# A change to a kernel

A Trainium2 kernel in raw Bass. Each change is traced through the code before it is run; then its result is given, and at the end why.

## The inputs

From the reference program:

~~~python
kernel_name = 'mk_cond_resid_d4_seqx_r8_8ac655'
~~~

The reference program's inputs, by name, type and shape:

~~~text
x: float32 [8, 128, 512]
condB_coeff: float32 [8]
itok_B_0_2: int32 [8]
itok_B_14_62: int32 [8]
itok_B_3_7: int32 [8]
mask_Bx4096x4096_ik1: int32 [8, 512, 512]
L0_cond_W: float32 [512, 512]
L0_cond_b: float32 [512]
L1_cond_W: float32 [512, 512]
L1_cond_lora_A: float32 [5, 512, 32]
L1_cond_lora_B_w: float32 [512, 32]
L2_cond_W: float32 [512, 512]
L2_cond_b: float32 [512]
L2_cond_lora_A: float32 [64, 512, 16]
L2_cond_lora_B: float32 [64, 512, 16]
L3_cond_A: float32 [8, 512, 16]
L3_cond_B: float32 [8, 16, 512]
~~~

## The kernel

This version passes the check below.

~~~python
from contextlib import ExitStack
import concourse.bass as bass
from concourse import mybir
P = 128
F32 = mybir.dt.float32
F32R = mybir.dt.float32r
I32 = mybir.dt.int32
ALU = mybir.AluOpType
ACT = mybir.ActivationFunctionType
def lora_stack_kernel(nc, x, coeff, idx1, idx2, idx3, mask, w0, b0, w1, a1, b1, w2, b2, a2, bm2, a3, bm3, consts, out):
    B, S, D = x.shape
    C = D // P
    NPAIR = B // 2
    R1 = a1.shape[2]
    R2 = a2.shape[2]
    R3 = bm3.shape[1]
    Q = 4
    SCALE1, SCALE2 = 0.5, 2.0
    W2B = 2 * S
    assert S == P and R1 * Q == P and 2 * R2 * Q == P and 2 * R3 * Q == P
    groups = [("x", 0), ("x", 1)] + [("w0", c) for c in range(C)] + [("w1", c) for c in range(C)]
    groups += [("x1", 0), ("b1", 0), ("x1", 1)]
    for p in range(NPAIR):
        more = p + 1 < NPAIR
        fill1 = [[("x", 2 * p + 2)] * more, [("b2", p)], [("a3", p)], [("b3", p)]]
        fill2 = [[("x1", 2 * p + 2)] * more, [("x", 2 * p + 3)] * more, [], []]
        for o in range(C):
            groups += fill1[o] + [("w2", o)] * (p == 0)
        for o in range(C):
            groups += fill2[o]
        groups += [("x1", 2 * p + 3)] * more
    number = {g: n for n, g in enumerate(groups)}
    split_number = {g: n for n, g in enumerate([g for g in groups if g[0] != "w0"])}
    low_number = {(layer, p): 3 * p + layer - 1 for p in range(NPAIR) for layer in (1, 2, 3)}
    raws = [("w", 0), ("m", 0), ("w", 1), ("m", 1), ("w", 2)] + [("m", b) for b in range(2, B)]
    RAW = 4
    raw_number = {g: n for n, g in enumerate(raws)}
    with ExitStack() as ctx:
        def sb(name, shape, dt=F32):
            return ctx.enter_context(nc.sbuf_tensor(name, shape, dt))
        def ps(name, shape):
            return ctx.enter_context(nc.psum_tensor(name, shape, F32))
        def sem(name):
            return ctx.enter_context(nc.semaphore(name))
        const_sb = sb("const_sb", [P, P + W2B])
        ident = const_sb[:, 0:P]
        pairmask = const_sb[:, P:P + W2B]
        ident_r = sb("ident_r", [P, P], F32R)
        idx_sb = sb("idx_sb", [1, 3 * B], I32)
        coeff_sb = sb("coeff_sb", [P, B])
        coeff2 = sb("coeff2", [P, B])
        ncoeff = sb("ncoeff", [P, B])
        xsum = sb("xsum", [P, B])
        b0_sb = sb("b0_sb", [P, D])
        b2_sb = sb("b2_sb", [P, C])
        junk = sb("junk", [P, D], mybir.dt.bfloat16)
        raw = [sb(f"raw{i}", [P, C, D]) for i in range(RAW)]
        x_in = [sb(f"x_in{i}", [P, 2, D]) for i in range(2)]
        a1_in = sb("a1_in", [P, C, 4, R1])
        a2_in = sb("a2_in", [P, C, 4, R2])
        bm2_in = sb("bm2_in", [P, C, 4, R2])
        a3_in = sb("a3_in", [P, C, 4, R3])
        bm3_in = sb("bm3_in", [2 * R3, 2, D])
        b1_in = sb("b1_in", [P, C, R1])
        turn_b = sb("turn_b", [P, C, Q, 2 * R2])
        turn_a = sb("turn_a", [P, C, Q, 2 * R3])
        w0t = sb("w0t", [P, C, D])
        w1t = [sb(f"w1t_{s}", [P, C, D], F32R) for s in ("hi", "lo")]
        w2t = [sb(f"w2t_{s}", [P, C, D], F32R) for s in ("hi", "lo")]
        e_sum_sb = sb("e_sum_sb", [P, C, D])
        e_hi_sb = [sb(f"e_hi{i}", [P, C, D], F32R) for i in range(2)]
        e_lo_sb = [sb(f"e_lo{i}", [P, C, D], F32R) for i in range(2)]
        xt = [[sb(f"xt{i}_{s}", [P, C, S], F32R) for s in ("hi", "lo")] for i in range(2)]
        x1_sb = [sb(f"x1_{i}", [P, D]) for i in range(2)]
        x1t = [sb(f"x1t_{s}", [P, C, W2B], F32R) for s in ("hi", "lo")]
        x2t = [sb(f"x2t_{s}", [P, C, W2B], F32R) for s in ("hi", "lo")]
        x3t = [sb(f"x3t_{s}", [P, C, W2B], F32R) for s in ("hi", "lo")]
        a1_st = sb("a1_st", [P, C, 2, Q, R1], F32R)
        a2_st = sb("a2_st", [P, C, Q, 2 * R2], F32R)
        b3_st = sb("b3_st", [P, C, Q, 2 * R3], F32R)
        b1_st = sb("b1_st", [P, D], F32R)
        b2_st = sb("b2_st", [P, D], F32R)
        a3_st = sb("a3_st", [P, D], F32R)
        low_sb = sb("low_sb", [P, W2B], F32R)
        out_sb = [sb(f"out_sb{i}", [P, D]) for i in range(2)]
        ps_a = [ps(f"ps_a{i}", [P, D]) for i in range(2)]
        ps_t = [ps(f"ps_t{i}", [P, C, P]) for i in range(2)]
        ps_l = [ps(f"ps_l{i}", [P, D])[:, 0:W2B] for i in range(2)]
        ps_low = ps("ps_low", [P, D])
        ps_o = ps("ps_o", [P, D])
        const_in = sem("const_in")
        coeff_in = sem("coeff_in")
        bias_in = sem("bias_in")
        idx_in = sem("idx_in")
        raw_in = [sem(f"raw_in{i}") for i in range(RAW)]
        x_arrived = [sem(f"x_arrived{i}") for i in range(2)]
        b1_arrived = sem("b1_arrived")
        picked = [sem(f"picked{p}") for p in range(NPAIR)]
        diag0_added = sem("diag0_added")
        diag_added = sem("diag_added")
        ident_ready = sem("ident_ready")
        coeff_ready = sem("coeff_ready")
        staged = sem("staged")
        a1_hi = sem("a1_hi")
        a2_hi = sem("a2_hi")
        a1_done = sem("a1_done")
        a2_done = sem("a2_done")
        xsum_done = sem("xsum_done")
        tr_ready = sem("tr_ready")
        tr_hi = sem("tr_hi")
        tr_done = sem("tr_done")
        e_sum = sem("e_sum")
        e_hi = sem("e_hi")
        e_lo = [sem("e_lo_dve"), sem("e_lo_pool")]
        a_ready = sem("a_ready")
        x1_done = sem("x1_done")
        low_ready = sem("low_ready")
        low_hi = sem("low_hi")
        low_done = sem("low_done")
        l_ready = sem("l_ready")
        l_hi = sem("l_hi")
        l_done = sem("l_done")
        o_ready = sem("o_ready")
        o_done = sem("o_done")
        out_sent = [sem(f"out_sent{i}") for i in range(2)]
        block = ctx.enter_context(nc.Block())
        @block.sync
        def _(sp):
            def load_raw(kind, n):
                i = raw_number[kind, n]
                if i >= RAW:
                    was, m = raws[i - RAW]
                    if was == "m":
                        sp.wait_ge(e_sum, 2 * m + 2)
                    else:
                        sp.wait_ge(tr_ready, number[f"w{m}", C - 1] + 1)
                if kind == "w":
                    src, dst = (w0, w1, w2)[n], raw[i % RAW][:, :, :]
                else:
                    src, dst = mask[n], raw[i % RAW][:, :, :].bitcast(I32)
                sp.dma_start(dst, src.rearrange("(c p) n -> p c n", p=P)).then_inc(raw_in[i % RAW], 16)
            def load_x(p):
                if p >= 2:
                    sp.wait_ge(tr_ready, number["x", 2 * p - 3] + 1)
                    sp.wait_ge(xsum_done, 2 * p - 2)
                sp.dma_start(x_in[p % 2][:, :, :],
                             x[2 * p:2 * p + 2].rearrange("b s d -> s b d")).then_inc(x_arrived[p % 2], 16)
            def pick(p):
                if p >= 2:
                    sp.wait_ge(tr_ready, number["b3", p - 2] + 1)
                    sp.wait_ge(staged, 2 * p - 1)
                    sp.wait_ge(a1_done, 2 * p - 2)
                    sp.wait_ge(a2_done, p - 1)
                for b in (2 * p, 2 * p + 1):
                    def index(k, n):
                        return sp.value_load(idx_sb[0:1, k * B + b:k * B + b + 1], min_val=0, max_val=n - 1)
                    i1 = index(0, a1.shape[0])
                    sp.dma_start(a1_in[:, :, b % 4, :],
                                 a1[bass.ds(i1, 1)].rearrange("l (c p) r -> p (l c) r", p=P)).then_inc(picked[p], 16)
                    i2 = index(1, a2.shape[0])
                    sp.dma_start(a2_in[:, :, b % 4, :],
                                 a2[bass.ds(i2, 1)].rearrange("l (c p) r -> p (l c) r", p=P)).then_inc(picked[p], 16)
                    sp.dma_start(bm2_in[:, :, b % 4, :],
                                 bm2[bass.ds(i2, 1)].rearrange("l (p c) r -> p (l c) r", p=P)).then_inc(picked[p], 16)
                    i3 = index(2, a3.shape[0])
                    sp.dma_start(a3_in[:, :, b % 4, :],
                                 a3[bass.ds(i3, 1)].rearrange("l (p c) r -> p (l c) r", p=P)).then_inc(picked[p], 16)
                    sp.dma_start(bm3_in[R3 * (b % 2):R3 * (b % 2) + R3, p % 2, :],
                                 bm3[bass.ds(i3, 1)].rearrange("l r i -> (l r) i")).then_inc(picked[p], 16)
            sp.dma_start(const_sb[:, :], consts).then_inc(const_in, 16)
            load_x(0)
            load_raw("w", 0)
            load_raw("m", 0)
            for k, src in enumerate((idx1, idx2, idx3)):
                sp.dma_start(idx_sb[0:1, k * B:(k + 1) * B], src.rearrange("(a n) -> a n", a=1)).then_inc(idx_in, 16)
            load_raw("w", 1)
            load_raw("m", 1)
            sp.dma_start(b1_in[:, :, :], b1.rearrange("(p c) r -> p c r", p=P)).then_inc(b1_arrived, 16)
            sp.wait_ge(idx_in, 48)
            pick(0)
            load_raw("w", 2)
            load_x(1)
            load_raw("m", 2)
            pick(1)
            load_raw("m", 3)
            for p in range(NPAIR):
                if p + 2 < NPAIR:
                    load_x(p + 2)
                    load_raw("m", 2 * p + 4)
                    pick(p + 2)
                    load_raw("m", 2 * p + 5)
                for b in (2 * p, 2 * p + 1):
                    sp.wait_ge(o_done, b + 1)
                    sp.dma_start(out[b], out_sb[b % 2][:, :]).then_inc(out_sent[b % 2], 16)
            for i in range(2):
                sp.wait_ge(out_sent[i], 16 * NPAIR)
        @block.gpsimd
        def _(pool):
            def diagonal(k):
                i = raw_number["w", k]
                pool.wait_ge(raw_in[i % RAW], 16 * (i // RAW + 1))
                for c in range(C):
                    d = raw[i % RAW][:, c, c * P:(c + 1) * P]
                    last = nc.gpsimd.tensor_tensor(d, d, ident, ALU.add)
                last.then_inc(diag_added, 1)
            def e_rest(b):
                pool.wait_ge(e_hi, 2 * b + 2)
                part = slice(C // 2, C)
                nc.gpsimd.tensor_tensor(e_lo_sb[b % 2][:, part, :], e_sum_sb[:, part, :],
                                        e_hi_sb[b % 2][:, part, :].bitcast(F32), ALU.subtract).then_inc(e_lo[1], 1)
            def a1_rest(p):
                for b in range(2):
                    pool.wait_ge(a1_hi, 2 * p + b + 1)
                    nc.gpsimd.tensor_tensor(a1_st[:, :, b, Q - 1, :], a1_in[:, :, p % 2 * 2 + b, :],
                                            a1_st[:, :, b, 0, :].bitcast(F32), ALU.subtract).then_inc(a1_done, 1)
            def a2_rest(p):
                pool.wait_ge(a2_hi, p + 1)
                src = a2_in[:, :, p % 2 * 2:p % 2 * 2 + 2, :].rearrange("p c b r -> p c (b r)")
                nc.gpsimd.tensor_tensor(a2_st[:, :, Q - 1, :], src, a2_st[:, :, 0, :].bitcast(F32),
                                        ALU.subtract).then_inc(a2_done, 1)
            pool.dma_start(coeff_sb[:, :], coeff.partition_broadcast(P)).then_inc(coeff_in, 16)
            pool.dma_start(b0_sb[:, :], b0.partition_broadcast(P)).then_inc(bias_in, 16)
            pool.dma_start(b2_sb[:, :], b2.rearrange("(c p) -> p c", p=P),
                           allow_slow_non_contiguous=True).then_inc(bias_in, 16)
            pool.wait_ge(const_in, 16)
            e_rest(0)
            diagonal(1)
            e_rest(1)
            diagonal(2)
            a1_rest(0)
            a2_rest(0)
            e_rest(2)
            for p in range(NPAIR - 1):
                e_rest(2 * p + 3)
                a1_rest(p + 1)
                if 2 * p + 4 < B:
                    e_rest(2 * p + 4)
                a2_rest(p + 1)
        @block.tensor
        def _(pe):
            def group(g, blocks):
                n = number[g]
                if n >= 2:
                    if groups[n - 2][0] == "w0":
                        pe.wait_ge(tr_hi, n - 1)
                    else:
                        pe.wait_ge(tr_done, split_number[groups[n - 2]] + 1)
                for m, cols, src in blocks:
                    last = pe.transpose(ps_t[n % 2][0:m, cols[0], 0:cols[1]], src, ident[0:cols[1], 0:cols[1]])
                last.then_inc(tr_ready, 1)
            def x_turn(b):
                pe.wait_ge(x_arrived[b // 2 % 2], 16 * (b // 4 + 1))
                group(("x", b), [(P, (c, P), x_in[b // 2 % 2][:, b % 2, c * P:(c + 1) * P]) for c in range(C)])
            def w_turn(k, c):
                r = raw[raw_number["w", k] % RAW]
                if k:
                    pe.wait_ge(diag_added, k)
                else:
                    pe.wait_ge(diag0_added, 1)
                group((f"w{k}", c), [(P, (o, P), r[:, o, c * P:(c + 1) * P]) for o in range(C)])
            def x1_turn(b):
                pe.wait_ge(x1_done, b + 1)
                group(("x1", b), [(P, (c, P), x1_sb[b % 2][:, c * P:(c + 1) * P]) for c in range(C)])
            def columns_turn(name, p, src):
                pe.wait_ge(staged, {"b1": 1, "b2": 2 * p + 2, "a3": 2 * p + 3}[name])
                group((name, p), [(P, (c, P), src[:, c, :, :]) for c in range(C)])
            def b3_turn(p):
                pe.wait_ge(picked[p], 16 * 10)
                group(("b3", p), [(P, (c, 2 * R3), bm3_in[:, p % 2, c * P:(c + 1) * P]) for c in range(C)])
            def natural(b):
                pe.wait_ge(tr_done, split_number["x", b] + 1)
                if b >= 2:
                    pe.wait_ge(x1_done, b - 1)
                if b % 2 == 0 and b >= 4:
                    pe.wait_ge(o_done, b - 2)
                xh, xl = xt[b % 2]
                eh, el = e_hi_sb[b % 2], e_lo_sb[b % 2]
                for c in range(C):
                    if c % 2 == 0:
                        pe.wait_ge(e_lo[c // 2], b + 1)
                    pe.matmul(ps_a[b % 2][:, :], xh[:, c, :], eh[:, c, :], start=(c == 0), stop=False)
                    pe.matmul(ps_a[b % 2][:, :], xl[:, c, :], eh[:, c, :], start=False, stop=False)
                    last = pe.matmul(ps_a[b % 2][:, :], xh[:, c, :], el[:, c, :], start=False, stop=(c == C - 1))
                last.then_inc(a_ready, 1)
            def low(layer, p, src, stack):
                n = low_number[layer, p]
                if n:
                    pe.wait_ge(low_done, n)
                if layer == 1:
                    for b in range(2):
                        if b == 1:
                            pe.wait_ge(tr_done, split_number["x1", 2 * p + 1] + 1)
                        for c in range(C):
                            for s in range(2):
                                last = pe.matmul(ps_low[:, b * S:(b + 1) * S], stack[:, c, b, :, :],
                                                 src[s][:, c, b * S:b * S + S],
                                                 start=(c == 0 and s == 0), stop=(c == C - 1 and s == 1))
                else:
                    for c in range(C):
                        pe.wait_ge(l_done, 8 * p + 4 * (layer - 2) + c + 1)
                        for s in range(2):
                            last = pe.matmul(ps_low[:, 0:W2B], stack[:, c, :, :], src[s][:, c, :],
                                             start=(c == 0 and s == 0), stop=(c == C - 1 and s == 1))
                last.then_inc(low_ready, 1)
            def turned(layer, p, src, w, second, fill):
                f = 2 * p + layer - 1
                for o in range(C):
                    if 4 * f + o >= 2:
                        pe.wait_ge(l_done, 4 * f + o - 1)
                    cols = slice(o * P, (o + 1) * P)
                    for c in range(C):
                        pe.matmul(ps_l[o % 2], w[0][:, c, cols], src[0][:, c, :], start=(c == 0), stop=False)
                        pe.matmul(ps_l[o % 2], w[0][:, c, cols], src[1][:, c, :], start=False, stop=False)
                        pe.matmul(ps_l[o % 2], w[1][:, c, cols], src[0][:, c, :], start=False, stop=False)
                    if o == 0:
                        pe.wait_ge(low_done, low_number[layer, p] + 1)
                    pe.matmul(ps_l[o % 2], second[:, cols], low_sb[:, :], start=False, stop=True)\
                        .then_inc(l_ready, 1)
                    fill(o)
            def layer1(p):
                def fill(o):
                    if o == 0 and p + 1 < NPAIR:
                        x_turn(2 * p + 2)
                    if o == 1:
                        columns_turn("b2", p, turn_b)
                    if o == 2:
                        columns_turn("a3", p, turn_a)
                    if o == 3:
                        b3_turn(p)
                    if p == 0:
                        w_turn(2, o)
                pe.wait_ge(tr_done, split_number["x1", 2 * p] + 1)
                pe.wait_ge(a1_done, 2 * p + 2)
                low(1, p, x1t, a1_st)
                turned(1, p, x1t, w1t, b1_st, fill)
            def layer2(p):
                def fill(o):
                    if o == 0 and p + 1 < NPAIR:
                        x1_turn(2 * p + 2)
                    if o == 1 and p + 1 < NPAIR:
                        x_turn(2 * p + 3)
                pe.wait_ge(tr_done, split_number["b3", p] + 1)
                if p == 0:
                    pe.wait_ge(tr_done, split_number["w2", C - 1] + 1)
                pe.wait_ge(a2_done, p + 1)
                low(2, p, x2t, a2_st)
                turned(2, p, x2t, w2t, b2_st, fill)
            def layer3(p):
                low(3, p, x3t, b3_st)
                banks = (ps_o, ps_a[0])
                if p:
                    pe.wait_ge(o_done, 2 * p)
                pe.wait_ge(x1_done, min(2 * p + 3, B))
                for b in range(2):
                    for c in range(C):
                        for s in range(2):
                            pe.matmul(banks[b][:, c * P:(c + 1) * P], x3t[s][:, c, b * S:(b + 1) * S], ident_r[:, :],
                                      start=(c == 0 and s == 0), stop=False, skip_group_check=True)
                if p + 1 < NPAIR:
                    x1_turn(2 * p + 3)
                pe.wait_ge(low_done, low_number[3, p] + 1)
                for b in range(2):
                    pe.matmul(banks[b][:, :], low_sb[:, b * S:(b + 1) * S], a3_st[:, :], start=False, stop=True,
                              skip_group_check=True).then_inc(o_ready, 1)
            pe.wait_ge(const_in, 16)
            x_turn(0)
            x_turn(1)
            for c in range(C):
                w_turn(0, c)
            natural(0)
            for c in range(C):
                w_turn(1, c)
            x1_turn(0)
            natural(1)
            columns_turn("b1", 0, turn_b)
            x1_turn(1)
            pe.wait_ge(ident_ready, 1)
            for p in range(NPAIR):
                layer1(p)
                if p + 1 < NPAIR:
                    natural(2 * p + 2)
                layer2(p)
                if p + 1 < NPAIR:
                    natural(2 * p + 3)
                layer3(p)
        @block.scalar
        def _(act):
            def round_group(g, dst, view=None, scale=1.0):
                act.wait_ge(tr_ready, number[g] + 1)
                src = ps_t[number[g] % 2][:, :, :] if view is None else view(ps_t[number[g] % 2])
                act.activation(dst, src, ACT.Copy, scale=scale).then_inc(tr_hi, 1)
            def x_round(b):
                act.wait_ge(x_arrived[b // 2 % 2], 16 * (b // 4 + 1))
                act.wait_ge(coeff_ready, 2)
                if b:
                    act.wait_ge(xsum_done, b)
                act.activation(junk[:, :], x_in[b // 2 % 2][:, b % 2, :], ACT.Copy, scale=ncoeff[:, b:b + 1],
                               accum_out=xsum[:, b:b + 1]).then_inc(xsum_done, 1)
                if b >= 2:
                    act.wait_ge(a_ready, b - 1)
                round_group(("x", b), xt[b % 2][0][:, :, :])
            def e_round(b):
                for h in range(2):
                    act.wait_ge(e_sum, 2 * b + h + 1)
                    if b >= 2:
                        act.wait_ge(a_ready, b - 1)
                    part = slice(2 * h, 2 * h + 2)
                    act.activation(e_hi_sb[b % 2][:, part, :], e_sum_sb[:, part, :], ACT.Copy).then_inc(e_hi, 1)
            def x1_round(b):
                round_group(("x1", b), x1t[0][:, :, (b % 2) * S:(b % 2 + 1) * S])
            def natural_order(t):
                return t[:, :, :].rearrange("k c q -> k q c")
            def b2_round(p):
                round_group(("b2", p), b2_st[:, :].rearrange("k (q c) -> k q c", c=C), natural_order, SCALE2)
            def a3_round(p):
                round_group(("a3", p), a3_st[:, :].rearrange("k (q c) -> k q c", c=C), natural_order)
            def b3_round(p):
                round_group(("b3", p), b3_st[:, :, 0:Q - 1, :],
                            lambda t: t[:, :, 0:2 * R3].unsqueeze(2).broadcast_to([P, C, Q - 1, 2 * R3]))
            def block_round(layer, p, o):
                act.wait_ge(l_ready, 8 * p + 4 * (layer - 1) + o + 1)
                if layer == 1:
                    act.activation(x2t[0][:, o, :], ps_l[o % 2], ACT.Copy).then_inc(l_hi, 1)
                else:
                    act.activation(x3t[0][:, o, :], ps_l[o % 2], ACT.Identity, bias=b2_sb[:, o:o + 1])\
                       .then_inc(l_hi, 1)
            def outs(p):
                for b in range(2):
                    act.wait_ge(o_ready, 2 * p + b + 1)
                    if p:
                        act.wait_ge(out_sent[b], 16 * p)
                    act.activation(out_sb[b][:, :], (ps_o, ps_a[0])[b][:, :], ACT.Copy).then_inc(o_done, 1)
            def stage(dst, src, last_group):
                if last_group:
                    act.wait_ge(tr_ready, number[last_group] + 1)
                act.activation(dst[:, :, :, :], src.unsqueeze(2).broadcast_to([P, C, Q, 2 * R2]), ACT.Copy)\
                   .then_inc(staged, 1)
            def pair_of(t, p):
                return t[:, :, p % 2 * 2:p % 2 * 2 + 2, :].rearrange("p c b r -> p c (b r)")
            def adapters_stage(p):
                act.wait_ge(picked[p], 16 * 10)
                stage(turn_b, pair_of(bm2_in, p), ("b2", p - 1) if p else ("b1", 0))
                stage(turn_a, pair_of(a3_in, p), ("a3", p - 1) if p else None)
            def a1_stack(p):
                if p:
                    act.wait_ge(low_ready, low_number[1, p - 1] + 1)
                for b in range(2):
                    act.activation(a1_st[:, :, b, 0:Q - 1, :],
                                   a1_in[:, :, p % 2 * 2 + b, :].unsqueeze(2).broadcast_to([P, C, Q - 1, R1]),
                                   ACT.Copy).then_inc(a1_hi, 1)
            def a2_stack(p):
                if p:
                    act.wait_ge(low_ready, low_number[2, p - 1] + 1)
                act.activation(a2_st[:, :, 0:Q - 1, :],
                               pair_of(a2_in, p).unsqueeze(2).broadcast_to([P, C, Q - 1, 2 * R2]),
                               ACT.Copy).then_inc(a2_hi, 1)
            act.wait_ge(const_in, 16)
            act.activation(ident_r[:, :], ident, ACT.Copy).then_inc(ident_ready, 1)
            x_round(0)
            x_round(1)
            for c in range(C):
                round_group(("w0", c), w0t[:, c, :].rearrange("p (o q) -> p o q", o=C))
            e_round(0)
            act.wait_ge(b1_arrived, 16)
            stage(turn_b, b1_in[:, :, :], None)
            for c in range(C):
                round_group(("w1", c), w1t[0][:, c, :].rearrange("p (o q) -> p o q", o=C))
            x1_round(0)
            e_round(1)
            round_group(("b1", 0), b1_st[:, :].rearrange("k (q c) -> k q c", c=C), natural_order, SCALE1)
            adapters_stage(0)
            a1_stack(0)
            a2_stack(0)
            x1_round(1)
            e_round(2)
            act.wait_ge(bias_in, 32)
            for p in range(NPAIR):
                more = p + 1 < NPAIR
                if more:
                    x_round(2 * p + 2)
                if p == 0:
                    round_group(("w2", 0), w2t[0][:, 0, :].rearrange("p (o q) -> p o q", o=C))
                if more:
                    e_round(2 * p + 3)
                for o, turn in enumerate((None, b2_round, a3_round, b3_round)):
                    block_round(1, p, o)
                    if turn:
                        turn(p)
                    if p == 0 and o:
                        round_group(("w2", o), w2t[0][:, o, :].rearrange("p (o q) -> p o q", o=C))
                if more:
                    adapters_stage(p + 1)
                    a1_stack(p + 1)
                for o in range(C):
                    block_round(2, p, o)
                    if more and o == 0:
                        x1_round(2 * p + 2)
                        if 2 * p + 4 < B:
                            e_round(2 * p + 4)
                    if more and o == 1:
                        x_round(2 * p + 3)
                if more:
                    a2_stack(p + 1)
                    x1_round(2 * p + 3)
                outs(p)
        @block.vector
        def _(dve):
            def rest_group(g, dst, hi, view=None, scale=1.0):
                dve.wait_ge(tr_hi, number[g] + 1)
                src = ps_t[number[g] % 2][:, :, :] if view is None else view(ps_t[number[g] % 2])
                if scale == 1.0:
                    op = dve.tensor_tensor(dst, src, hi.bitcast(F32), ALU.subtract)
                else:
                    op = dve.scalar_tensor_tensor(dst, src, scale, hi.bitcast(F32), ALU.mult, ALU.subtract)
                op.then_inc(tr_done, 1)
            def x_rest(b):
                rest_group(("x", b), xt[b % 2][1][:, :, :], xt[b % 2][0][:, :, :])
            def e_build(b):
                i = raw_number["m", b]
                dve.wait_ge(raw_in[i % RAW], 16 * (i // RAW + 1))
                for h in range(2):
                    part = slice(2 * h, 2 * h + 2)
                    if b:
                        dve.wait_ge(e_lo[h], b)
                    dve.scalar_tensor_tensor(e_sum_sb[:, part, :], raw[i % RAW][:, part, :].bitcast(I32),
                                             coeff2[:, b:b + 1], w0t[:, part, :], ALU.mult, ALU.add)\
                        .then_inc(e_sum, 1)
            def e_rest(b):
                dve.wait_ge(e_hi, 2 * b + 1)
                part = slice(0, C // 2)
                dve.tensor_tensor(e_lo_sb[b % 2][:, part, :], e_sum_sb[:, part, :],
                                  e_hi_sb[b % 2][:, part, :].bitcast(F32), ALU.subtract).then_inc(e_lo[0], 1)
            def x1_take(b):
                dve.wait_ge(a_ready, b + 1)
                dve.wait_ge(xsum_done, b + 1)
                if b >= 2:
                    dve.wait_ge(tr_ready, number["x1", b - 2] + 1)
                dve.scalar_tensor_tensor(x1_sb[b % 2][:, :], ps_a[b % 2][:, :], xsum[:, b:b + 1], b0_sb[:, :],
                                         ALU.add, ALU.add).then_inc(x1_done, 1)
            def x1_rest(b):
                cols = slice((b % 2) * S, (b % 2 + 1) * S)
                rest_group(("x1", b), x1t[1][:, :, cols], x1t[0][:, :, cols])
            def natural_order(rows):
                return lambda t: t[rows, :, :].rearrange("k c q -> k q c")
            def third_rows(t, g, scale):
                rows = slice(2 * R1, 3 * R1)
                part = t[rows, :].rearrange("k (q c) -> k q c", c=C)
                rest_group(g, part, part, natural_order(rows), scale)
            def b3_rest(p):
                rest_group(("b3", p), b3_st[:, :, Q - 1, :], b3_st[:, :, 0, :], lambda t: t[:, :, 0:2 * R3])
            def low_take(layer, p):
                n = low_number[layer, p]
                dve.wait_ge(low_ready, n + 1)
                rows = slice(R1, 2 * R1)
                if layer == 1:
                    dve.tensor_copy(low_sb[:, :], ps_low[:, 0:W2B]).then_inc(low_hi, 1)
                    dve.wait_ge(low_hi, n + 1)
                    dve.tensor_tensor(low_sb[rows, :], ps_low[rows, 0:W2B], low_sb[rows, :].bitcast(F32),
                                      ALU.subtract).then_inc(low_done, 1)
                    return
                dve.tensor_tensor(low_sb[:, :], ps_low[:, 0:W2B], pairmask, ALU.mult).then_inc(low_hi, 1)
                dve.wait_ge(low_hi, n + 1)
                for b in range(2):
                    cols = slice(b * S, (b + 1) * S)
                    last = dve.scalar_tensor_tensor(low_sb[rows, cols], ps_low[rows, cols],
                                                    pairmask[rows, b * S:b * S + 1], low_sb[rows, cols].bitcast(F32),
                                                    ALU.mult, ALU.subtract)
                last.then_inc(low_done, 1)
            def block_rest(layer, p, o):
                dve.wait_ge(l_hi, 8 * p + 4 * (layer - 1) + o + 1)
                if layer == 1:
                    dve.tensor_tensor(x2t[1][:, o, :], ps_l[o % 2], x2t[0][:, o, :].bitcast(F32),
                                      ALU.subtract).then_inc(l_done, 1)
                else:
                    dve.scalar_tensor_tensor(x3t[1][:, o, :], ps_l[o % 2], b2_sb[:, o:o + 1],
                                             x3t[0][:, o, :].bitcast(F32), ALU.add, ALU.subtract).then_inc(l_done, 1)
            def w_rest(k, w, c):
                rest_group((f"w{k}", c), w[1][:, c, :].rearrange("p (o q) -> p o q", o=C),
                           w[0][:, c, :].rearrange("p (o q) -> p o q", o=C))
            dve.wait_ge(coeff_in, 16)
            dve.tensor_scalar(ncoeff[:, :], coeff_sb[:, :], -1.0, None, ALU.mult).then_inc(coeff_ready, 1)
            dve.tensor_scalar(coeff2[:, :], coeff_sb[:, :], 2.0, None, ALU.mult).then_inc(coeff_ready, 1)
            dve.wait_ge(coeff_ready, 2)
            dve.wait_ge(const_in, 16)
            x_rest(0)
            x_rest(1)
            dve.wait_ge(raw_in[0], 16)
            for c in range(C):
                d = raw[0][:, c, c * P:(c + 1) * P]
                last = dve.tensor_tensor(d, d, ident, ALU.add)
            last.then_inc(diag0_added, 1)
            dve.wait_ge(tr_hi, number["w0", C - 1] + 1)
            e_build(0)
            e_rest(0)
            for c in range(C):
                w_rest(1, w1t, c)
            dve.wait_ge(bias_in, 32)
            x1_take(0)
            x1_rest(0)
            e_build(1)
            e_rest(1)
            x1_take(1)
            third_rows(b1_st, ("b1", 0), SCALE1)
            x1_rest(1)
            e_build(2)
            e_rest(2)
            for p in range(NPAIR):
                more = p + 1 < NPAIR
                low_take(1, p)
                if more:
                    x_rest(2 * p + 2)
                if p == 0:
                    w_rest(2, w2t, 0)
                if more:
                    e_build(2 * p + 3)
                for o in range(C):
                    block_rest(1, p, o)
                    if o == 0 and more:
                        e_rest(2 * p + 3)
                    if o == 1:
                        third_rows(b2_st, ("b2", p), SCALE2)
                    if o == 2:
                        third_rows(a3_st, ("a3", p), 1.0)
                    if o == 3:
                        b3_rest(p)
                    if p == 0 and o:
                        w_rest(2, w2t, o)
                if more:
                    x1_take(2 * p + 2)
                low_take(2, p)
                for o in range(C):
                    block_rest(2, p, o)
                    if o == 0 and more:
                        x1_rest(2 * p + 2)
                        if 2 * p + 4 < B:
                            e_build(2 * p + 4)
                    if o == 1 and more:
                        x_rest(2 * p + 3)
                        if 2 * p + 4 < B:
                            e_rest(2 * p + 4)
                if more:
                    x1_take(2 * p + 3)
                low_take(3, p)
                if more:
                    x1_rest(2 * p + 3)
_INS = ["x", "condB_coeff", "itok_B_0_2", "itok_B_14_62", "itok_B_3_7", "mask_Bx4096x4096_ik1",
        "L0_cond_W", "L0_cond_b", "L1_cond_W", "L1_cond_lora_A", "L1_cond_lora_B_w",
        "L2_cond_W", "L2_cond_b", "L2_cond_lora_A", "L2_cond_lora_B", "L3_cond_A", "L3_cond_B"]
def kernel(**inputs):
    import numpy as _np
    import concourse.bacc as _bacc
    from concourse import mybir as _mybir
    from concourse.bass_utils import run_bass_kernel_spmd as _run
    nc = _bacc.Bacc("TRN2", target_bir_lowering=False, num_devices=1)
    arrays, args = {}, []
    for name in _INS:
        a = _np.ascontiguousarray(inputs[name])
        arrays[f"in_{name}_dram"] = a
        args.append(nc.dram_tensor(f"in_{name}_dram", a.shape, _mybir.dt.from_np(a.dtype), kind="ExternalInput").ap())
    rows, half = _np.arange(128) // 16 % 2, _np.arange(256) // 128
    consts = _np.concatenate([_np.eye(128, dtype=_np.float32),
                              (rows[:, None] == half[None, :]).astype(_np.float32)], axis=1)
    arrays["consts_dram"] = _np.ascontiguousarray(consts)
    args.append(nc.dram_tensor("consts_dram", consts.shape, _mybir.dt.float32, kind="ExternalInput").ap())
    args.append(nc.dram_tensor("out_dram", (8, 128, 512), _mybir.dt.float32, kind="ExternalOutput").ap())
    lora_stack_kernel(nc, *args)
    r = _run(nc, [arrays], core_ids=[0])
    return r.results[0]["out_dram"]
~~~

## The check

Each version is built for the chip and then run in the instruction-level simulator with its race detector on. The run must end, and the outputs must be finite and agree with the reference within bounds. A version can fail by a data race, a semaphore race, a deadlock, NaN or inf, wrong values, a read of memory that it has not written, or a refusal by the build. The simulator fills memory that was never written with NaN and refuses most reads of bytes that still belong to an earlier tile. The race detector takes semaphore waits and drains, with what follows from them, as order. Queue order serves between TensorE's matmuls and transposes, except in the row-tile case below; on another engine it does not order a compute instruction's write after an earlier compute instruction's read, whatever the distance. It also counts as data races, when nothing orders them, two engines on one PSUM bank and 32-partition quadrant, reads included; two matmuls from different row tiles of one tiling mode into one bank and quadrant; and two Pool instructions in which different Q7 cores both read or both write the same 16 partitions, the cores being counted from each operand's start partition. A wait on an engine's compute instruction covers its earlier compute instructions. Most reads of SBUF or PSUM bytes last written under another tensor's name are refused, padding included.

## Change 1, to the kernel above

~~~diff
--- before.py
+++ after.py
@@ -18,8 +18,8 @@
     SCALE1, SCALE2 = 0.5, 2.0
     W2B = 2 * S
     assert S == P and R1 * Q == P and 2 * R2 * Q == P and 2 * R3 * Q == P
-    groups = [("x", 0), ("x", 1)] + [("w0", c) for c in range(C)] + [("w1", c) for c in range(C)]
-    groups += [("x1", 0), ("b1", 0), ("x1", 1)]
+    groups = [("x", 0), ("x", 1)] + [("w0", c) for c in range(C)]
+    groups += [("w1", 0), ("w1", 1), ("x1", 0), ("w1", 2), ("w1", 3), ("x1", 1), ("b1", 0)]
     for p in range(NPAIR):
         more = p + 1 < NPAIR
         fill1 = [[("x", 2 * p + 2)] * more, [("b2", p)], [("a3", p)], [("b3", p)]]
@@ -32,7 +32,7 @@
     number = {g: n for n, g in enumerate(groups)}
     split_number = {g: n for n, g in enumerate([g for g in groups if g[0] != "w0"])}
     low_number = {(layer, p): 3 * p + layer - 1 for p in range(NPAIR) for layer in (1, 2, 3)}
-    raws = [("w", 0), ("m", 0), ("w", 1), ("m", 1), ("w", 2)] + [("m", b) for b in range(2, B)]
+    raws = [("w", 0), ("m", 0), ("m", 1), ("w", 1), ("w", 2)] + [("m", b) for b in range(2, B)]
     RAW = 4
     raw_number = {g: n for n, g in enumerate(raws)}
     with ExitStack() as ctx:
@@ -173,8 +173,8 @@
             load_raw("m", 0)
             for k, src in enumerate((idx1, idx2, idx3)):
                 sp.dma_start(idx_sb[0:1, k * B:(k + 1) * B], src.rearrange("(a n) -> a n", a=1)).then_inc(idx_in, 16)
+            load_raw("m", 1)
             load_raw("w", 1)
-            load_raw("m", 1)
             sp.dma_start(b1_in[:, :, :], b1.rearrange("(p c) r -> p c r", p=P)).then_inc(b1_arrived, 16)
             sp.wait_ge(idx_in, 48)
             pick(0)
@@ -224,8 +224,8 @@
                            allow_slow_non_contiguous=True).then_inc(bias_in, 16)
             pool.wait_ge(const_in, 16)
             e_rest(0)
+            e_rest(1)
             diagonal(1)
-            e_rest(1)
             diagonal(2)
             a1_rest(0)
             a2_rest(0)
@@ -368,12 +368,14 @@
             for c in range(C):
                 w_turn(0, c)
             natural(0)
-            for c in range(C):
-                w_turn(1, c)
+            natural(1)
+            w_turn(1, 0)
+            w_turn(1, 1)
             x1_turn(0)
-            natural(1)
+            w_turn(1, 2)
+            w_turn(1, 3)
+            x1_turn(1)
             columns_turn("b1", 0, turn_b)
-            x1_turn(1)
             pe.wait_ge(ident_ready, 1)
             for p in range(NPAIR):
                 layer1(p)
@@ -389,23 +391,23 @@
                 act.wait_ge(tr_ready, number[g] + 1)
                 src = ps_t[number[g] % 2][:, :, :] if view is None else view(ps_t[number[g] % 2])
                 act.activation(dst, src, ACT.Copy, scale=scale).then_inc(tr_hi, 1)
-            def x_round(b):
+            def x_sum(b):
                 act.wait_ge(x_arrived[b // 2 % 2], 16 * (b // 4 + 1))
                 act.wait_ge(coeff_ready, 2)
                 if b:
                     act.wait_ge(xsum_done, b)
                 act.activation(junk[:, :], x_in[b // 2 % 2][:, b % 2, :], ACT.Copy, scale=ncoeff[:, b:b + 1],
                                accum_out=xsum[:, b:b + 1]).then_inc(xsum_done, 1)
+            def x_round(b):
                 if b >= 2:
                     act.wait_ge(a_ready, b - 1)
                 round_group(("x", b), xt[b % 2][0][:, :, :])
-            def e_round(b):
-                for h in range(2):
-                    act.wait_ge(e_sum, 2 * b + h + 1)
-                    if b >= 2:
-                        act.wait_ge(a_ready, b - 1)
-                    part = slice(2 * h, 2 * h + 2)
-                    act.activation(e_hi_sb[b % 2][:, part, :], e_sum_sb[:, part, :], ACT.Copy).then_inc(e_hi, 1)
+            def e_round(b, h):
+                act.wait_ge(e_sum, 2 * b + h + 1)
+                if b >= 2:
+                    act.wait_ge(a_ready, b - 1)
+                part = slice(2 * h, 2 * h + 2)
+                act.activation(e_hi_sb[b % 2][:, part, :], e_sum_sb[:, part, :], ACT.Copy).then_inc(e_hi, 1)
             def x1_round(b):
                 round_group(("x1", b), x1t[0][:, :, (b % 2) * S:(b % 2 + 1) * S])
             def natural_order(t):
@@ -456,50 +458,73 @@
                                ACT.Copy).then_inc(a2_hi, 1)
             act.wait_ge(const_in, 16)
             act.activation(ident_r[:, :], ident, ACT.Copy).then_inc(ident_ready, 1)
+            def w_round(k, w, c):
+                round_group((f"w{k}", c), w[:, c, :].rearrange("p (o q) -> p o q", o=C))
             x_round(0)
             x_round(1)
             for c in range(C):
-                round_group(("w0", c), w0t[:, c, :].rearrange("p (o q) -> p o q", o=C))
-            e_round(0)
+                w_round(0, w0t, c)
+            for b in range(2):
+                for h in range(2):
+                    e_round(b, h)
+                x_sum(b)
             act.wait_ge(b1_arrived, 16)
             stage(turn_b, b1_in[:, :, :], None)
-            for c in range(C):
-                round_group(("w1", c), w1t[0][:, c, :].rearrange("p (o q) -> p o q", o=C))
+            w_round(1, w1t[0], 0)
+            w_round(1, w1t[0], 1)
             x1_round(0)
-            e_round(1)
+            w_round(1, w1t[0], 2)
+            w_round(1, w1t[0], 3)
+            x1_round(1)
             round_group(("b1", 0), b1_st[:, :].rearrange("k (q c) -> k q c", c=C), natural_order, SCALE1)
+            a1_stack(0)
             adapters_stage(0)
-            a1_stack(0)
             a2_stack(0)
-            x1_round(1)
-            e_round(2)
             act.wait_ge(bias_in, 32)
             for p in range(NPAIR):
                 more = p + 1 < NPAIR
+                if p == 0:
+                    e_round(2, 0)
+                    e_round(2, 1)
                 if more:
                     x_round(2 * p + 2)
                 if p == 0:
-                    round_group(("w2", 0), w2t[0][:, 0, :].rearrange("p (o q) -> p o q", o=C))
-                if more:
-                    e_round(2 * p + 3)
-                for o, turn in enumerate((None, b2_round, a3_round, b3_round)):
-                    block_round(1, p, o)
-                    if turn:
-                        turn(p)
-                    if p == 0 and o:
-                        round_group(("w2", o), w2t[0][:, o, :].rearrange("p (o q) -> p o q", o=C))
-                if more:
+                    w_round(2, w2t[0], 0)
+                block_round(1, p, 0)
+                if more:
+                    e_round(2 * p + 3, 0)
+                block_round(1, p, 1)
+                b2_round(p)
+                if p == 0:
+                    w_round(2, w2t[0], 1)
+                block_round(1, p, 2)
+                a3_round(p)
+                if p == 0:
+                    w_round(2, w2t[0], 2)
+                if more:
+                    e_round(2 * p + 3, 1)
+                block_round(1, p, 3)
+                b3_round(p)
+                if p == 0:
+                    w_round(2, w2t[0], 3)
+                if more:
+                    x_sum(2 * p + 2)
                     adapters_stage(p + 1)
                     a1_stack(p + 1)
-                for o in range(C):
-                    block_round(2, p, o)
-                    if more and o == 0:
-                        x1_round(2 * p + 2)
-                        if 2 * p + 4 < B:
-                            e_round(2 * p + 4)
-                    if more and o == 1:
-                        x_round(2 * p + 3)
-                if more:
+                block_round(2, p, 0)
+                if more:
+                    x1_round(2 * p + 2)
+                if 2 * p + 4 < B:
+                    e_round(2 * p + 4, 0)
+                block_round(2, p, 1)
+                if more:
+                    x_round(2 * p + 3)
+                block_round(2, p, 2)
+                if 2 * p + 4 < B:
+                    e_round(2 * p + 4, 1)
+                block_round(2, p, 3)
+                if more:
+                    x_sum(2 * p + 3)
                     a2_stack(p + 1)
                     x1_round(2 * p + 3)
                 outs(p)
@@ -515,16 +540,14 @@
                 op.then_inc(tr_done, 1)
             def x_rest(b):
                 rest_group(("x", b), xt[b % 2][1][:, :, :], xt[b % 2][0][:, :, :])
-            def e_build(b):
+            def e_build(b, h):
                 i = raw_number["m", b]
                 dve.wait_ge(raw_in[i % RAW], 16 * (i // RAW + 1))
-                for h in range(2):
-                    part = slice(2 * h, 2 * h + 2)
-                    if b:
-                        dve.wait_ge(e_lo[h], b)
-                    dve.scalar_tensor_tensor(e_sum_sb[:, part, :], raw[i % RAW][:, part, :].bitcast(I32),
-                                             coeff2[:, b:b + 1], w0t[:, part, :], ALU.mult, ALU.add)\
-                        .then_inc(e_sum, 1)
+                part = slice(2 * h, 2 * h + 2)
+                if b:
+                    dve.wait_ge(e_lo[h], b)
+                dve.scalar_tensor_tensor(e_sum_sb[:, part, :], raw[i % RAW][:, part, :].bitcast(I32),
+                                         coeff2[:, b:b + 1], w0t[:, part, :], ALU.mult, ALU.add).then_inc(e_sum, 1)
             def e_rest(b):
                 dve.wait_ge(e_hi, 2 * b + 1)
                 part = slice(0, C // 2)
@@ -589,55 +612,69 @@
                 d = raw[0][:, c, c * P:(c + 1) * P]
                 last = dve.tensor_tensor(d, d, ident, ALU.add)
             last.then_inc(diag0_added, 1)
-            dve.wait_ge(tr_hi, number["w0", C - 1] + 1)
-            e_build(0)
-            e_rest(0)
-            for c in range(C):
-                w_rest(1, w1t, c)
+            for b in range(2):
+                for h in range(2):
+                    if b == 0:
+                        dve.wait_ge(tr_hi, number["w0", 2 * h + 1] + 1)
+                    e_build(b, h)
+                e_rest(b)
+            w_rest(1, w1t, 0)
             dve.wait_ge(bias_in, 32)
             x1_take(0)
+            w_rest(1, w1t, 1)
             x1_rest(0)
-            e_build(1)
-            e_rest(1)
             x1_take(1)
+            w_rest(1, w1t, 2)
+            w_rest(1, w1t, 3)
+            x1_rest(1)
             third_rows(b1_st, ("b1", 0), SCALE1)
-            x1_rest(1)
-            e_build(2)
-            e_rest(2)
             for p in range(NPAIR):
                 more = p + 1 < NPAIR
+                if p == 0:
+                    e_build(2, 0)
+                    e_build(2, 1)
                 low_take(1, p)
+                if p == 0:
+                    e_rest(2)
                 if more:
                     x_rest(2 * p + 2)
                 if p == 0:
                     w_rest(2, w2t, 0)
-                if more:
-                    e_build(2 * p + 3)
-                for o in range(C):
-                    block_rest(1, p, o)
-                    if o == 0 and more:
-                        e_rest(2 * p + 3)
-                    if o == 1:
-                        third_rows(b2_st, ("b2", p), SCALE2)
-                    if o == 2:
-                        third_rows(a3_st, ("a3", p), 1.0)
-                    if o == 3:
-                        b3_rest(p)
-                    if p == 0 and o:
-                        w_rest(2, w2t, o)
-                if more:
+                block_rest(1, p, 0)
+                if more:
+                    e_build(2 * p + 3, 0)
+                block_rest(1, p, 1)
+                third_rows(b2_st, ("b2", p), SCALE2)
+                if p == 0:
+                    w_rest(2, w2t, 1)
+                block_rest(1, p, 2)
+                third_rows(a3_st, ("a3", p), 1.0)
+                if p == 0:
+                    w_rest(2, w2t, 2)
+                if more:
+                    e_build(2 * p + 3, 1)
+                block_rest(1, p, 3)
+                b3_rest(p)
+                if p == 0:
+                    w_rest(2, w2t, 3)
+                if more:
+                    e_rest(2 * p + 3)
                     x1_take(2 * p + 2)
                 low_take(2, p)
-                for o in range(C):
-                    block_rest(2, p, o)
-                    if o == 0 and more:
-                        x1_rest(2 * p + 2)
-                        if 2 * p + 4 < B:
-                            e_build(2 * p + 4)
-                    if o == 1 and more:
-                        x_rest(2 * p + 3)
-                        if 2 * p + 4 < B:
-                            e_rest(2 * p + 4)
+                block_rest(2, p, 0)
+                if more:
+                    x1_rest(2 * p + 2)
+                if 2 * p + 4 < B:
+                    e_build(2 * p + 4, 0)
+                block_rest(2, p, 1)
+                if more:
+                    x_rest(2 * p + 3)
+                block_rest(2, p, 2)
+                if 2 * p + 4 < B:
+                    e_build(2 * p + 4, 1)
+                block_rest(2, p, 3)
+                if 2 * p + 4 < B:
+                    e_rest(2 * p + 4)
                 if more:
                     x1_take(2 * p + 3)
                 low_take(3, p)
~~~

### Trace

1. Hunks in order.
- `groups`: "x1" 0 moves after "w1" 1, "b1" goes last. This changes `ps_t` parity and `tr_ready`/`tr_hi`/`tr_done` numbers.
- `raws` and SP loads: mask 1 takes slot 2, w1 slot 3.
- Pool: `e_rest(1)` before `diagonal(1)`.
- PE: `natural(1)` right after `natural(0)`, turns reordered.
- ACT helpers: `x_sum` split from `x_round`; `e_round` by half.
- ACT prologue: new order, `a1_stack(0)` before `adapters_stage(0)`, `e_round(2)` moved into the loop.
- ACT loop: halves of e interleaved.
- DVE helper and order: `e_build(b, h)`, same interleaving.

2. Do the group numbers match all three engines? New list: x0=0, x1=1, w0 2..5, w1_0=6, w1_1=7, X0=8, w1_2=9, w1_3=10, X1=11, b1=12 (X for "x1"). PE issues w1_0, w1_1, X0, w1_2, w1_3, X1, b1. ACT rounds in that order. DVE: `w_rest(1, w1t, 0)`, `w_rest(1, w1t, 1)`, `x1_rest(0)`, then 2, 3, `x1_rest(1)`, `third_rows(b1_st...)`. Split numbers are w1_0=2, w1_1=3, X0=4, w1_2=5, w1_3=6, X1=7, b1=8, so DVE's ninth `tr_done` is b1. All agree.

3. Are the `ps_t` banks released correctly? n=6 and n=7 follow w0 groups 4 and 5: `pe.wait_ge(tr_hi, n - 1)` gives 5 and 6. n=8 waits `tr_done` 3 (w1_0), n=9 waits 4, n=10 waits 5 (X0), n=11 waits 6, n=12 waits 7. Each bank's reader is ACT and then DVE behind `tr_hi`, so PE writes only after both. In the loop for p=0 the order x2, w2_0, b2, w2_1, a3, w2_2, b3, w2_3, X2, x3, X3 is kept on ACT and DVE.

4. Raw slots. w0=0, m0=1, m1=2, w1=3, w2=4 (slot 0), m2=5 (slot 1), m3=6 (slot 2), m4=7 (slot 3). w2 waits `tr_ready` 6, m2 waits `e_sum` 2, m3 waits `raws[2]`=m1, so `e_sum` 4, and m4 waits w1: `tr_ready` 11. `diagonal(1)` waits `raw_in[3]` 16 and `diagonal(2)` waits `raw_in[0]` 32. Each overwrite is behind the slot's last reader.

5. Can the prologue deadlock around `natural(1)`? It needs `e_lo` 2 on both. DVE: `e_build(0,0)`, `(0,1)`, `e_rest(0)`, `e_build(1,·)`, `e_rest(1)`; Pool runs `e_rest(0)`, `e_rest(1)` with no diagonal between; ACT rounds both b before any w1 round. `tr_hi` 4 and 6 guard `w0t` halves: x0, x1, w0_0, w0_1 make 4, so part 0:2 is written. Progress is free. Then `x1_take(0)` waits `a_ready` 1 and `xsum_done` 1, supplied by `x_sum(0)`.

6. Does the half-wise e pipeline stay ordered? `e_build(b,h)` waits `e_lo[h]` ≥ b; DVE's `e_rest` waited `e_hi` 2b+1 and Pool's 2b+2, covering ACT's reads. `e_sum` counts rise 2b+1, 2b+2 in issue order. For b=2, `e_hi_sb[0]` waits `a_ready` 1. Middle trip b=4: `e_round(4,0)` waits `e_sum` 9 and `a_ready` 3, and `natural(2)` precedes layer 2 on PE. Last trip b=7: `e_build(7,·)` in p=2, consumed by `natural(7)` after `layer2(2)`.

7. `x_sum` moved later: `load_x(2)` waits `xsum_done` 2, and `load_x(3)` waits 4, reached by `x_sum(3)` at the end of p=0's layer 2. `x1_take(2)` waits 3; ACT's `x_sum(2)` stands before anything needing it. `x_round` lost the `x_arrived` wait, but reads only `ps_t` behind `tr_ready`. These moves hold.

8. Next, `a1_stack(0)` in ACT's prologue. It reads `a1_in[:, :, p % 2 * 2 + b, :]`, written by SP's DMA `a1_in[:, :, b % 4, :]` with `.then_inc(picked[p], 16)`. Its own wait is `if p: act.wait_ge(low_ready, ...)`, absent for p=0. Before the change the preceding call was `adapters_stage(0)`, whose first line is `act.wait_ge(picked[p], 16 * 10)`; that was the cover. Now `adapters_stage(0)` comes after.

9. Does another wait on ACT imply it? Prior ACT waits: `const_in`, `tr_ready` up to 13, `e_sum` up to 4, `x_arrived`, `coeff_ready`, `xsum_done`, `b1_arrived` 16. PE waits `picked` only in `b3_turn`, after b1's turn. DVE and Pool never wait on `picked`. `b1_arrived` belongs to a DMA issued earlier than `pick(0)`, and the Trainium skill's DMA page says completion is not FIFO even per issuing engine, so its count tells nothing of `pick(0)`'s data. No chain remains: the ACT reads of `a1_in` slots 0 and 1 are unordered with the DMA writes.

10. Is it met on every schedule? The missing order is a property of the waits, not of timing, so a detector that takes semaphore waits as order sees it each run. The adapter loads are early, so the bytes have probably landed by ACT's turn after nine `tr_done` steps; a NaN or unwritten read would need a late DMA. Pool's `a1_rest(0)` also reads `a1_in`, behind `a1_hi`. For p+1≥1 the order is still `adapters_stage(p + 1)` then `a1_stack(p + 1)`, and `a2_stack(0)` still follows the `picked` wait.

11. Remaining: `e_round(2,·)` and `e_build(2,·)` at loop start. `low(1, 0)` needs `a1_done` 2, from Pool after `diagonal(2)`; w2's load waits only `tr_ready` 6. m2 needs `e_sum` 2. No cycle. `pick(2)` waits `tr_ready` 20, from `b3_turn(0)` in PE's `layer1(0)`, and `staged` 3, `a1_done` 2, `a2_done` 1, reached in the prologues.

12. Weighing: numbering, banks, slots and progress hold. One fault stands: ACT's first `a1_stack` reads DMA-filled `a1_in` with no wait on `picked[0]`. Expected to be reported as a data race in SBUF, ahead of the less likely unwritten read.

Verdict before the run: it fails with a data race (chance of passing: 4 in 100).

### Result

The version failed with a data race.

~~~text
RaceCondition: Single-core race (core 0)
READ(a1_in) without proper synchronization with prior op WRITE(a1_in) that updates picked0 to 16, but this READ only waited on picked0 >= 0. The prior op is SDMA packets on HWDGE queue of SP (qSPDynamicHW) engines 0,1,2,3,4,5,6,7,8,9,10,11,12,13,14,15 (#10 on engine 0).
Prior Instruction I-76 :  SP DMACopy out=[dt.float32@a1_in_set:[[512, 128], [128, 4], [1, 32]], R64[SP_bcreg0_lo:SP_bcreg0_hi]] in=[dt.float32@in_L1_cond_lora_A_dram_set:R[SP_tmp_74][[32, 128], [4096, 4], [1, 32]], R64[SP_bcreg0_lo:SP_bcreg0_hi]] queue=qSPDynamicHW mode=Copy oob_is_err=True cce_op=AluOpType.bypass single_packet=False ant_dge_precooked=True  update:S[picked0]+=16
Current Instruction I-1670 : ACT Activation out=[dt.float32r@a1_st_set:[[1024, 128], [256, 4], [1, 96]]] in=[dt.float32@a1_in_set:[[512, 128], [128, 4], [0, 3], [1, 32]], 0, 1, 0] func=ActivationFunctionType.Copy  update:S[a1_hi]++1
~~~

## Trying a fix

Step 8 of the trace found this fault. I-1670 is the Copy in `a1_stack(0)`, which reads `a1_in` and updates `a1_hi`; I-76 is a `pick(0)` DMA whose `picked0` reaches 16. ACT has only `picked0 >= 0`, because the 160 wait follows in `adapters_stage(0)`.

~~~diff
--- before.py
+++ after.py
@@ -445,4 +445,5 @@
                 stage(turn_a, pair_of(a3_in, p), ("a3", p - 1) if p else None)
             def a1_stack(p):
+                act.wait_ge(picked[p], 16 * 10)
                 if p:
                     act.wait_ge(low_ready, low_number[1, p - 1] + 1)
~~~

Ten DMAs add 16 each, so the wait for 160 covers both `a1_in` slots, and Pool's reads follow through `a1_hi`. `a1_stack(0)` stays first. SP issues `pick(0)` after only `idx_in` 48, and `adapters_stage(0)` already needed the same count, so no cycle is added. One order the first fault could have hidden is `b1_st`, now last: `low_done` 1 comes after `third_rows` on DVE and covers it. A missed hidden race is the remaining risk. Chance of passing: 93 in 100.

The patched version passed the check.

The run confirms the wait and shows no second fault under this check; the patched version was not run on a chip. The patch cures the fault and keeps the new order of the prologue. The ACT calls that follow wait for nothing new: `adapters_stage(0)`, the next one, already waited for the same count, and for later pairs the line repeats a wait already made. The same wait before the prologue's `a1_stack(0)` call would also serve.

## Why change 1 failed

The deciding rule, from the Trainium skill's DMA page, is that a DMA's full completion increment shows that its data has landed; in this kernel no wait that ACT had passed stood for it. Before the change, the wait in `adapters_stage(0)` came first in ACT's program and protected the reads in `a1_stack(0)`. On a chip the failing version has the same missing order and could read stale or partly landed adapters; how often was not measured.

The trace in hindsight. The trace's verdict was right, and steps 8 and 9 decided it. One count is false: step 10's "after nine `tr_done` steps". ACT's wait for `tr_ready` 13 follows PE's group 12, which waits for `tr_done` 7, so seven are implied; the ninth is b1's own rest, which may come after the read. Step 3's "Each bank's reader is ACT and then DVE" is also too broad: DVE never reads the w0 groups, and for these `tr_hi` alone releases the bank. The finding depends on neither. The message settles nothing about whether the bytes had landed by then. It does not name Pool's `a1_rest(0)` of step 10; the patched version orders that read through `a1_hi`.

To carry over. When calls on one engine are reordered, look for a wait inside an earlier helper that covered a later helper's DMA-filled reads, and trace the first trip, where conditional waits such as those under `if p:` are absent.
